# A change to a kernel

A Trainium2 kernel in raw Bass. Each change is traced through the code before it is run; then its result is given, and at the end why.

## The inputs

From the reference program:

~~~python
kernel_name = 'mk_metaformer_d1_conv_nchw512_r4_9f839a'
_drawn_inputs = setup_inputs
def setup_inputs(seed: int=0):
    np.random.seed(seed)
    _w = jnp.asarray
    def _rec_inputs():
        import jax
        import jax.numpy as jnp
        _gk = jax.random.key(seed)
        x = -0.0003957 + 1 * jax.random.normal(jax.random.fold_in(_gk, 1), (8, 128, 56, 56), jnp.float32)
        return x
    x = _rec_inputs()
    def _L0_conv_setup():
        import jax, jax.numpy as jnp
        import numpy as np
        KSZ = 7
        HEADS = 16
        DIM = 128
        key = jax.random.key(seed)
        k0, k1, k2, k3 = jax.random.split(key, 4)
        B, C, H, W = (8, DIM, 56, 56)
        x = jax.random.normal(k0, (B, C, H, W), jnp.float32)
        qkv_w = jax.random.normal(k1, (3 * C, C), jnp.float32) * 0.02
        rpb = jax.random.normal(k2, (HEADS, 2 * KSZ - 1, 2 * KSZ - 1), jnp.float32) * 0.02
        proj_w = jax.random.normal(k3, (C, C), jnp.float32) * 0.02
        proj_b = jnp.zeros((C,), jnp.float32)
        return {'x': x, 'qkv_w': qkv_w, 'rpb': rpb, 'proj_w': proj_w, 'proj_b': proj_b}
    _L0_conv_all = _L0_conv_setup()
    _L0_conv_in = {k: v for k, v in _L0_conv_all.items() if k in ('qkv_w', 'rpb', 'proj_w', 'proj_b')}
    del _L0_conv_all
    def _L0_ffn_setup():
        import jax, jax.numpy as jnp
        import numpy as np
        TOP_K = 2
        key = jax.random.key(seed)
        ks = jax.random.split(key, 6)
        B, T, C, E, H = (4, 1024, 128, 8, 512)
        x = jax.random.normal(ks[0], (B, T, C), dtype=jnp.float32)
        W_router = jax.random.normal(ks[1], (C, E), dtype=jnp.float32) * 0.02
        W1 = jax.random.normal(ks[2], (E, C, H), dtype=jnp.float32) * 0.02
        b1 = jnp.zeros((E, H), dtype=jnp.float32)
        W2 = jax.random.normal(ks[3], (E, H, C), dtype=jnp.float32) * 0.02
        b2 = jnp.zeros((E, C), dtype=jnp.float32)
        return {'x': x, 'W_router': W_router, 'W1': W1, 'b1': b1, 'W2': W2, 'b2': b2}
    _L0_ffn_all = _L0_ffn_setup()
    _L0_ffn_in = {k: v for k, v in _L0_ffn_all.items() if k in ('W_router', 'W1', 'b1', 'W2', 'b2')}
    del _L0_ffn_all
    return {'x': x, 'L0_conv_qkv_w': _L0_conv_in['qkv_w'], 'L0_conv_rpb': _L0_conv_in['rpb'], 'L0_conv_proj_w': _L0_conv_in['proj_w'], 'L0_conv_proj_b': _L0_conv_in['proj_b'], 'L0_ffn_W_router': _L0_ffn_in['W_router'], 'L0_ffn_W1': _L0_ffn_in['W1'], 'L0_ffn_b1': _L0_ffn_in['b1'], 'L0_ffn_W2': _L0_ffn_in['W2'], 'L0_ffn_b2': _L0_ffn_in['b2']}
def setup_inputs(seed=0):
    import zlib
    import numpy as np
    out = dict(_drawn_inputs(seed))
    spreads = {'L0_conv_proj_b': (0.0, 0.1), 'L0_ffn_b1': (0.0, 0.376), 'L0_ffn_b2': (0.0, 0.1)}
    factors = {'L0_conv_qkv_w': 5.569, 'L0_conv_rpb': 8.0, 'L0_conv_proj_w': 5.564}
    for name, (base, spread) in spreads.items():
        noise = np.random.default_rng([zlib.crc32(name.encode()), seed]).standard_normal(out[name].shape)
        drawn = base * np.exp(spread * noise) if base else spread * noise
        out[name] = jnp.asarray(drawn.astype(out[name].dtype))
    for name, factor in factors.items():
        out[name] = (out[name] * factor).astype(out[name].dtype)
    return out
~~~

## The kernel

This version passes the check below. Parts that the changes do not touch are left out, as marked.

~~~python
from contextlib import ExitStack
import numpy as np
import concourse.bass as bass
from concourse import mybir
FP32 = mybir.dt.float32
BF16 = mybir.dt.bfloat16
I32 = mybir.dt.int32
U32 = mybir.dt.uint32
ALU = mybir.AluOpType
ACT = mybir.ActivationFunctionType
AX = mybir.AxisListType
C, H, W = 128, 56, 56
HEADS, HD, KSZ = 16, 8, 7
IMG = H * W
TS = 4
KW = TS + KSZ - 1
NKEY = KW * KW
NQ = TS * TS
STRIP = TS * W
PAIR = 2 * STRIP
NSTRIP = H // TS
NPAIR = NSTRIP // 2
NTILE = W // TS
UNITS = NTILE // 2
UPP = 2 * UNITS
# ... lines 26 to 28 left out
HALF = 112
VW = 2 * 64 + 1
E, FF = 8, 512
TOK = 448
QT = 4
FC = FF // 128
LAG = 2
QRING = 4
MASKED = -1.0e30
# ... lines 38 to 43 stand in the diff
def inverse_root(v, ve, r, t, var, eps, chain, n):
    done = 0
    def step(instruction):
        nonlocal done
        done += 1
        instruction.then_inc(chain, 1)
        v.wait_ge(chain, (NEWTON_OPS - 1) * n + done)
    step(v.tensor_scalar(ve, var, eps, None, ALU.add))
    step(v.tensor_scalar(t.bitcast(I32), ve.bitcast(I32), 1, None, ALU.arith_shift_right))
    step(v.tensor_scalar(r.bitcast(I32), t.bitcast(I32), -1.0, float(0x5F3759DF), ALU.mult, ALU.add))
    for k in range(NEWTON_STEPS):
        step(v.tensor_tensor(t, r, r, ALU.mult))
        step(v.scalar_tensor_tensor(out=t, in0=t, scalar=-0.5, in1=ve, op0=ALU.mult, op1=ALU.mult))
        last = v.scalar_tensor_tensor(out=r, in0=t, scalar=1.5, in1=r, op0=ALU.add, op1=ALU.mult)
        if k < NEWTON_STEPS - 1:
            step(last)
    return last
def build(nc, x, qkv_w_t, rpb, proj_w_t, proj_b, w_router, w1, b1, w2, b2, cst, win, pick, out):
    B = x.shape[0]
    NTOK = B * IMG
    PAIRS = B * NPAIR
    CT = NTOK // TOK
    FIRST = LAG + 1 + (PAIRS - 1 - LAG - 1) % 2
    xv = x.rearrange("b c h w -> c b (h w)")
    ov = out.rearrange("b c h w -> c b (h w)")
    with ExitStack() as ctx:
# ... lines 70 to 75 left out
        v_rows = nc.dram_tensor("v_rows", (B * H, KW, NTILE, VW), FP32, kind="Internal").ap()
        x1 = nc.dram_tensor("x1", (C, NTOK), FP32, kind="Internal").ap()
        pad_rows = nc.dram_tensor("pad_rows", (HEADS, PADW * PADW), FP32, kind="Internal").ap()
        cst_sb = sb("cst_sb", [128, TURN + 128])
        ident = cst_sb[:, 0:128]
        fold = cst_sb[:, 128:128 + NQ]
        own = cst_sb[:, 128 + NQ:128 + NQ + 8]
        avg = cst_sb[:, 128 + NQ + 8:TURN]
        proj_w_sb = sb("proj_w_sb", [C, C])
        proj_b_sb = sb("proj_b_sb", [C, 1])
        sm = ExitStack()
        def asb(name, shape, dt=FP32):
            return sm.enter_context(nc.sbuf_tensor(name, shape, dt))
        qkv_w_sb = asb("qkv_w_sb", [C, 3 * C])
        bias = asb("bias", [128, 3, 3, 2, 2 * NKEY])
        kimg = asb("kimg", [C, IMG])
        qring = asb("qring", [C, QRING * 2 * STRIP])
        xin = asb("xin", [C, PAIR])
        xres = asb("xres", [C, 2, STRIP])
        qexp = asb("qexp", [C, 2, 2, NTILE, HEADS, NQ])
        vwin = asb("vwin", [NKEY, 2, NTILE, VW])
        xc = asb("xc", [C, PAIR])
        sq = asb("sq", [C, PAIR])
        xn = asb("xn", [C, PAIR])
        ve = asb("ve", [HALF, 4])
        rstd = asb("rstd", [HALF, 4])
        nt = asb("nt", [HALF, 4])
        wmask = asb("wmask", [128, 3, 3, NKEY])
# ... lines 104 to 122 stand in the diff
            v_in0 v_in1 s_done add_done max_done sub_done exp_done t_done t_out av_done rec_done orec_done om_done
            o_done o_out proj_done proj_out out_done xres_in0 xres_in1 x1_store0 x1_store1""".split()
        s = {n: sem(n) for n in names}
        with nc.Block() as block:
            def pairs(eng, body):
                for I in range(LAG):
                    body(I, None, I % 2)
                for I in range(LAG, FIRST):
                    body(I, I - LAG, I % 2)
                with eng.Fori(FIRST, PAIRS - 1, 2) as I:
                    body(I, I - LAG, FIRST % 2)
                    body(I + 1, I + 1 - LAG, 1 - FIRST % 2)
# ... lines 135 to 140 stand in the diff
                return nc.s_assert_within(value, low, high, skip_runtime_bounds_check_because="the loop's range bounds it")
            def krow(J, st):
                j = J % NPAIR
                if st == 0:
                    row = 2 * TS * j - 3 * ((j + NPAIR - 1) // NPAIR)
                else:
                    row = 2 * TS * j + TS - 3 - 3 * (j // (NPAIR - 1))
# ... lines 148 to 152 left out
            def _(sp):
                sp.dma_start(cst_sb[:], cst).then_inc(s["cst_in"], 16)
                sp.dma_start(qkv_w_sb[:], qkv_w_t).then_inc(s["w_in"], 16)
                sp.dma_start(proj_w_sb[:], proj_w_t).then_inc(s["w_in"], 16)
                sp.dma_start(proj_b_sb[:], proj_b).then_inc(s["w_in"], 16)
                def load_x(I):
                    b = I // NPAIR
                    src = bass.AP(x.tensor, b * (C * IMG) + (I % NPAIR) * PAIR, [[IMG, C], [1, PAIR]])
# ... lines 161 to 163 left out
                def store_v(I):
                    sp.wait_ge(s["v_out"], 2 * I + 2)
                    row = KW * NTILE * VW
                    at = I * (2 * TS * row)
                    for kc in range(KW):
                        dst = bass.AP(v_rows.tensor, at + (kc * NTILE + 1) * VW,
                                      [[VW, NTILE - 2], [row, 2 * TS], [1, VW]])
                        sp.dma_start(dst, vrow[kc + 1:kc + 1 + TS * (NTILE - 3) + 1:TS]).then_inc(s["v_store"], 16)
                    for t, c0 in ((0, 0), (NTILE - 1, W - KW)):
                        dst = bass.AP(v_rows.tensor, at + t * VW, [[NTILE * VW, KW], [row, 2 * TS], [1, VW]])
                        sp.dma_start(dst, vrow[c0:c0 + KW]).then_inc(s["v_store"], 16)
                def spread_q(J, par):
                    sp.wait_ge(s["q_out"], J + 1)
                    if isinstance(J, int) and J < 2:
                        sp.wait_ge(s["zeroed"], par + 1)
                    else:
                        sp.wait_ge(s["s_done"], UPP * (J - 1))
                    for h in range(HEADS):
                        sp.dma_start(qexp[h * HD:(h + 1) * HD, par, :, :, h, :].rearrange("p s t q -> p (s t) q"),
                                     qring[h * HD:(h + 1) * HD, bass.ds((J % QRING) * PAIR, PAIR)]
                                     .rearrange("p (t q) -> p t q", q=NQ)).then_inc(s[f"q_exp{par}"], 16)
                def windows(J, st, tail):
                    sp.wait_ge(s["v_store"], V_DMAS * (PAIRS if tail else J + 2))
                    if not (isinstance(J, int) and J == 0):
                        sp.wait_ge(s["av_done"], UPP * J - UPP + UNITS * (st + 1))
                    src = bass.AP(v_rows.tensor, ((J // NPAIR) * H + krow(J, st)) * (KW * NTILE * VW),
                                  [[NTILE * VW, NKEY], [1, NTILE * VW]])
                    sp.dma_start(vwin[:, st].rearrange("p t c -> p (t c)"), src).then_inc(s[f"v_in{st}"], 16)
                def load_res(J, st):
                    b = J // NPAIR
                    if not (isinstance(J, int) and J == 0):
                        sp.wait_ge(s[f"x1_store{st}"], 16 * J)
                    src = bass.AP(x.tensor, b * (C * IMG) + (J % NPAIR) * PAIR + st * STRIP, [[IMG, C], [1, STRIP]])
                    sp.dma_start(xres[:, st, :], src).then_inc(s[f"xres_in{st}"], 16)
                def store_x1(J, st):
                    sp.wait_ge(s["proj_out"], 2 * J + st + 1)
                    sp.dma_start(x1[:, bass.ds(J * PAIR + st * STRIP, STRIP)], xres[:, st, :])\
                        .then_inc(s[f"x1_store{st}"], 16)
                def body(I, J, par):
                    if I is not None and not (isinstance(I, int) and I == PAIRS - 1):
                        load_x(I + 1)
                    if J is None:
                        store_v(I)
                        if I == LAG - 1:
                            spread_q(0, 0)
# ... lines 209 to 230 stand in the diff
            @block.tensor
            def _(pe):
                pe.wait_ge(s["cst_in"], 16)
                pe.wait_ge(s["w_in"], 48)
                def turn():
                    pe.wait_ge(s["gath_in"], 16 * HEADS)
                    for blk in range(2):
                        mm = pe.matmul(bank[4 + blk][:, 0:GRUN], cst_sb[:, TURN:TURN + 128], gath[:, blk, 0:GRUN],
                                       start=True, stop=True)
                    mm.then_inc(s["turned"], 1)
                def a_mean(I):
# ... lines 242 to 249 stand in the diff
                    for n in range(4):
                        mm = pe.matmul(ps_a[0:HALF, n:n + 1], sq[:, n * HALF:(n + 1) * HALF], avg[:, 0:1],
                                       start=True, stop=True)
                    mm.then_inc(s["var_done"], 1)
                def a_spread(I):
                    pe.wait_ge(s["rs_done"], I + 1)
                    for n in range(4):
                        mm = pe.matmul(ps_a[:, n * HALF:(n + 1) * HALF], rstd[:, n:n + 1].to_broadcast([HALF, 128]),
                                       ident[0:HALF, 0:HALF], start=True, stop=True)
                    mm.then_inc(s["spread_done"], 1)
                def a_q(I):
                    pe.wait_ge(s["xn_done"], I + 1)
# ... lines 262 to 269 stand in the diff
                    for n in range(4):
                        r = 4 * half + n
# ... lines 272 to 283 stand in the diff
                    if m == 0:
                        pe.wait_ge(s[f"q_exp{par}"], 16 * HEADS * (J // 2 + 1))
                    if m >= 2 or not (isinstance(J, int) and J == 0):
                        pe.wait_ge(s["add_done"], UPP * J + m - 1)
                    base = krow(J, st) * W
                    for t in range(2):
                        tile = 2 * u + t
                        k0 = min(max(TS * tile - 3, 0), W - KW)
                        keys = bass.AP(kimg[:].tensor, base + k0, [list(kimg[:].ap[0]), [W, KW], [1, KW]])
                        for blk in range(2):
                            mm = pe.matmul(ps_s[m % 2][:, 2 * t + blk, :],
# ... lines 295 to 309 stand in the diff
                    if u == 0:
                        pe.wait_ge(s[f"v_in{st}"], 16 * J + 16)
                    if not (isinstance(n, int) and n < 2):
                        pe.wait_ge(s["om_done"], n - 1)
                    for t in range(2):
                        for blk in range(2):
# ... lines 316 to 335 stand in the diff
                    for m in range(UPP):
# ... lines 337 to 363 stand in the diff
                v.memset(qexp[:, 1].rearrange("p s t h q -> p (s t h q)"), 0.0).then_inc(s["zeroed"], 1)
                v.memset(vrow[:, :, 64:65], 1.0).then_inc(s["pad_zero"], 1)
                v.wait_ge(s["cst_in"], 16)
                def a_center(I):
                    v.wait_ge(s["mean_done"], I + 1)
                    v.tensor_tensor(xc[:], xin[:], ps_a[:, 0:PAIR],
                                    ALU.subtract).then_inc(s["xc_done"], 1)
                def a_rstd(I):
                    v.wait_ge(s["var_done"], I + 1)
                    inverse_root(v, ve[:], rstd[:], nt[:], ps_a[0:HALF, 0:4], 1e-6, s["newton"], I).then_inc(s["rs_done"], 1)
# ... lines 374 to 407 stand in the diff
                    for blk in range(2):
                        i = v.tensor_tensor(
                            om[:, m % 2, blk::2, :].rearrange("p t (h d) -> p t h d", d=HD),
                            ps_av[m % 2][:, blk::2, blk:blk + 64].rearrange("p t (h d) -> p t h d", d=HD),
                            orec[:, blk::2, :].unsqueeze(3).to_broadcast([128, 2, 8, HD]), ALU.mult)
                    i.then_inc(s["om_done"], 1)
                def add_res(J, st):
# ... lines 415 to 421 stand in the diff
                    v.wait_ge(s["win_in"], 16 * 8)
                    for rt in range(3):
                        for ct in range(3):
                            for t in range(2):
                                tt = (0 if t == 0 else 1, 1, 1 if t == 0 else 2)[ct]
                                for blk in range(2):
                                    o_r, o_c = 6 - 3 * rt, 6 - 3 * tt
                                    i = v.tensor_tensor(
                                        bias[:, rt, ct, t, blk * NKEY:(blk + 1) * NKEY].rearrange("p (a b) -> p a b", b=KW),
                                        bank[4 + blk][:, 0:GW * PADW].rearrange("p (a b) -> p a b", b=PADW)[:, o_r:o_r + KW, o_c:o_c + KW],
                                        wmask[:, rt, tt].rearrange("p (a b) -> p a b", b=KW), ALU.add)
                            i.then_inc(s["bias_done"], 1)
                def body(I, J, par):
                    for m in range(UPP):
                        st, u = divmod(m, UNITS)
                        if J is not None:
# ... lines 438 to 461 stand in the diff
                g.wait_ge(s["pad_zero"], 2)
                g.dma_start(pad[:, 3:3 + RPB, 3:3 + RPB], rpb).then_inc(s["rpb_in"], 16)
                g.wait_ge(s["rpb_in"], 16)
                g.dma_start(pad_rows, pad[:].rearrange("h a b -> h (a b)")).then_inc(s["pad_out"], 16)
                for h in range(8):
                    g.dma_start(wmask[h * NQ:(h + 1) * NQ], win).then_inc(s["win_in"], 16)
                g.wait_ge(s["pad_out"], 16)
                for blk in range(2):
                    for h in range(8):
# ... lines 471 to 486 stand in the diff
                def a_square(I):
                    a.wait_ge(s["xc_done"], I + 1)
                    a.activation(sq[:], xc[:], ACT.Square).then_inc(s["sq_done"], 1)
                def a_q(I, par):
# ... lines 491 to 493 left out
                    for st in range(2):
                        dst = bass.AP(qring[:].tensor, (I % QRING) * PAIR + st * STRIP,
                                      [list(qring[:].ap[0]), [TS, TS], [NQ, NTILE], [1, TS]])
                        i = a.activation(dst, ps_a[:, st * STRIP:(st + 1) * STRIP]
                                         .rearrange("p (r t c) -> p r t c", r=TS, c=TS), ACT.Copy,
                                         scale=float(HD) ** -0.5)
                    i.then_inc(s["q_out"], 1)
                def a_k(I):
                    a.wait_ge(s["k_done"], I + 1)
                    at = within(I % NPAIR, 0, NPAIR - 1) * PAIR
                    a.activation(kimg[:, bass.ds(at, PAIR)], ps_a[:, 0:PAIR], ACT.Copy).then_inc(s["k_out"], 1)
                def a_v(I, half):
# ... lines 506 to 508 left out
                            a.wait_ge(s["pad_zero"], 2)
                        else:
                            a.wait_ge(s["v_store"], V_DMAS * I)
                    for blk in range(2):
                        i = a.activation(vrow[:, 4 * half:4 * half + 4, 65 * blk:65 * blk + 64],
# ... lines 514 to 526 stand in the diff
                        a.wait_ge(s["av_done"], n - 1)
                    a.activation(prt[:, m % 2].rearrange("p a q -> p (a q)"), ps_t[m % 2][0:NKEY, :], ACT.Copy)\
# ... lines 529 to 556 stand in the diff
        w2h = sb("w2h", [128, E * FC, C], BF16)
        w2l = sb("w2l", [128, E * FC, C], BF16)
        stage = sb("stage", [128, E * FF])
        wr_sb = sb("wr_sb", [C, E])
        b1_sb = sb("b1_sb", [128, E * FC])
        b2_sb = sb("b2_sb", [C, E])
# ... lines 563 to 566 left out
        xt = sb("xt", [C, 2, TOK])
        cc = sb("cc", [C, TOK])
        cq = sb("cq", [C, TOK])
        cn = sb("cn", [C, TOK])
        cnh = sb("cnh", [C, 2, TOK], BF16)
        cnl = sb("cnl", [C, 2, TOK], BF16)
# ... lines 573 to 577 left out
        at = sb("at", [HALF, QT, 8], U32)
# ... lines 579 to 591 left out
        ps_h = [bank[i] for i in (0, 1)]
        ps_y = [bank[i] for i in (3, 4)]
        ps_w = bank[5]
        ps_n = bank[6]
        ps_b = bank[7]
# ... lines 597 to 602 left out
        with nc.Block() as block:
# ... lines 604 to 614 left out
            assert CT % 2 == 0 and CT >= 8
            @block.sync
            def _(sp):
                sp.dma_start(stage[:].rearrange("p (e f) -> p e f", e=E), w1.rearrange("e c f -> c e f"))\
                    .then_inc(s["wc_in1"], 16)
                for dst, src in ((wr_sb, w_router), (b1_sb, b1), (b2_sb, b2), (pick_f, pick)):
# ... lines 621 to 623 left out
                def body(c, par, nxt):
# ... lines 625 to 630 left out
                    dst = bass.AP(out.tensor, b * (C * IMG) + (c % (IMG // TOK)) * TOK, [[IMG, C], [1, TOK]])
# ... lines 632 to 634 left out
                sp.dma_start(stage[:].rearrange("p (g c) -> p g c", c=C), w2.rearrange("e (f p) c -> p (e f) c", p=128))\
# ... lines 636 to 644 left out
            def _(pe):
# ... lines 646 to 650 left out
                def var(c, par):
                    pe.wait_ge(s["c_cq"], c + 1)
                    for n in range(QT):
                        mm = pe.matmul(ps_n[0:HALF, n:n + 1], cq[:, n * HALF:(n + 1) * HALF], avg[:, 0:1],
                                       start=True, stop=True)
                    mm.then_inc(s["c_var"], 1)
                def spread(c, par):
                    pe.wait_ge(s["c_r"], c + 1)
                    for n in range(QT):
                        mm = pe.matmul(ps_n[:, n * HALF:(n + 1) * HALF], cr[:, n:n + 1].to_broadcast([HALF, 128]),
                                       ident[0:HALF, 0:HALF], start=True, stop=True)
                    mm.then_inc(s["c_spread"], 1)
                def logit(c, par):
                    pe.wait_ge(s["c_n"], c + 1)
                    for n in range(QT):
                        mm = pe.matmul(ps_n[0:HALF, n * E:(n + 1) * E], cn[:, n * HALF:(n + 1) * HALF], wr_sb[:],
                                       start=True, stop=True)
                    mm.then_inc(s["c_logit"], 1)
                def part_t(c, par):
# ... lines 670 to 672 left out
                    for n in range(QT):
                        mm = pe.transpose(ps_b[:].bitcast(BF16)[0:3 * E, n * HALF:(n + 1) * HALF],
                                          parts[:, n].rearrange("p a e -> p (a e)"), ident_b[0:HALF, 0:HALF])
                    mm.then_inc(s["c_pt"], 1)
                PRO = {MEAN: mean, VAR: var, SPREAD: spread, LOGIT: logit, PARTT: part_t}
                def first(c, par, k):
# ... lines 679 to 685 left out
                    for a_, b_, st, sp_ in ((w1h, cnh, True, False), (w1h, cnl, False, False), (w1l, cnh, False, True)):
                        mm = pe.matmul(o[:, 0:TOK], a_[:, w], b_[:, par, :], start=st, stop=sp_)
                    mm.then_inc(s["h_pre"], 1)
                def second(c, par, k):
                    K = STEPS * c + k
                    e, f = divmod(k, FC)
# ... lines 692 to 695 left out
                    for n, (a_, b_) in enumerate(((w2h, hh), (w2h, hl), (w2l, hh))):
                        mm = pe.matmul(ps_y[e % 2][:, 0:TOK], a_[:, k, :], b_[:, r, :], start=(f == 0 and n == 0),
                                       stop=(f == FC - 1 and n == 2))
                    mm.then_inc(s["y_done"], 1)
# ... lines 700 to 723 left out
            def _(v):
# ... lines 725 to 727 left out
                v.tensor_tensor(w1l[:], stage[:], w1h[:], ALU.subtract).then_inc(s["split1"], 1)
                v.wait_ge(s["c_small"], 64)
                v.tensor_copy(pick_b[:], pick_f[:])
                v.tensor_copy(ident_b[:], ident)
                def center(c, par):
                    v.wait_ge(s["c_mean"], c + 1)
                    v.tensor_tensor(cc[:], xt[:, par, :], ps_n[:, 0:TOK], ALU.subtract).then_inc(s["c_cc"], 1)
# ... lines 735 to 740 left out
                def split(c, par):
# ... lines 742 to 746 left out
                    v.tensor_tensor(cnl[:, par, :], cn[:], cnh[:, par, :], ALU.subtract).then_inc(s["c_nl"], 1)
                def sort(c, par):
# ... lines 749 to 756 left out
                    for n in range(QT):
                        i = v.max_index(at[:, n], top[:, n], lg[:, n])
                    i.then_inc(s["c_route"], 1)
                    v.tensor_tensor(gap[:], top[:, :, 1], top[:, :, 0], ALU.subtract).then_inc(s["c_gap"], 1)
                    v.wait_ge(s["c_route"], route + 2)
                    v.tensor_copy(atf[:], at[:, :, 0:2]).then_inc(s["c_route"], 1)
                def combine(c, par):
                    route = ROUTE * c
                    done = 3
                    def link(i):
                        nonlocal done
                        done += 1
                        i.then_inc(s["c_route"], 1)
                        v.wait_ge(s["c_route"], route + done)
                    v.wait_ge(s["c_eg"], c + 1)
                    link(v.tensor_scalar(gap[:], eg[:], 1.0, None, ALU.add))
                    link(v.reciprocal(share[:, :, 0], gap[:]))
                    link(v.tensor_tensor(share[:, :, 1], share[:, :, 0], eg[:], ALU.mult))
                    for j in range(2):
                        link(v.tensor_tensor(hot[:, j], order[:].unsqueeze(1).to_broadcast([HALF, QT, E]),
                                             atf[:, :, j:j + 1].to_broadcast([HALF, QT, E]), ALU.is_equal))
                        link(v.tensor_tensor(hot[:, j], hot[:, j],
                                             share[:, :, j:j + 1].to_broadcast([HALF, QT, E]), ALU.mult))
                    link(v.tensor_tensor(comb[:], hot[:, 0], hot[:, 1], ALU.add))
                    for j in range(2):
                        link(v.tensor_copy(parts[:, :, j], comb[:]))
                        link(v.tensor_tensor(comb[:], comb[:], parts[:, :, j], ALU.subtract))
                    assert done == ROUTE
                    v.tensor_copy(parts[:, :, 2], comb[:]).then_inc(s["c_parts"], 1)
                PRO = {MEAN: center, VAR: rstd_, SPREAD: norm, SPREAD + 1: split, LOGIT: sort, LOGIT + 4: combine}
                def hidden(c, par, k):
# ... lines 788 to 794 left out
                    v.tensor_tensor(hl[:, r, :], hf[:, r, :], hh[:, r, :], ALU.subtract).then_inc(s["h_l"], 1)
# ... lines 796 to 811 left out
                def prologue():
# ... lines 813 to 818 left out
                    v.tensor_tensor(w2l[:].rearrange("p g c -> p (g c)"), stage[:], w2h[:].rearrange("p g c -> p (g c)"),
                                    ALU.subtract).then_inc(s["split2"], 1)
                tiles(v, prologue, body)
            @block.gpsimd
            def _(g):
# ... lines 824 to 837 left out
            def _(a):
# ... lines 839 to 841 left out
                def exp_gap(c, par):
                    a.wait_ge(s["c_gap"], c + 1)
                    a.activation(eg[:], gap[:], ACT.Exp).then_inc(s["c_eg"], 1)
                def comb_out(c, par):
# ... lines 846 to 848 left out
                    a.activation(combt[:, par, :], ps_b[:].bitcast(BF16)[0:3 * E, 0:TOK], ACT.Copy).then_inc(s["c_combt"], 1)
# ... lines 850 to 857 left out
                def weight_out(c, par, e):
# ... lines 859 to 862 left out
                    a.activation(wb[:, e % 2, :], ps_w[:, 0:TOK], ACT.Copy).then_inc(s["w_out"], 1)
# ... lines 864 to 875 left out
def constants():
    p = np.arange(128)
    ident = np.eye(128)
    fold = (p[:, None] % NQ == np.arange(NQ)).astype(np.float32)
    own = (p[:, None] // NQ == np.arange(8)).astype(np.float32)
    avg = np.full((128, 128), 1.0 / C)
    turn = (p[:, None] // NQ == p // NQ) & (p[:, None] % NQ == NQ - 1 - p % NQ)
    cst = np.concatenate([ident, fold, own, avg, turn], 1).astype(np.float32)
    win = np.full((TS, TS, 3, 3, KW, KW), MASKED, np.float32)
# ... lines 885 to 887 left out
    for qr in range(TS):
        for qc in range(TS):
# ... lines 890 to 893 left out
    pick = np.zeros((3 * E, E, 128), np.float32)
    for r in range(3 * E):
        pick[r, r % E] = 1.0
    return cst, win.reshape(NQ, 3, 3, NKEY), pick.reshape(3 * E, E * 128)
def kernel(x, L0_conv_qkv_w, L0_conv_rpb, L0_conv_proj_w, L0_conv_proj_b, L0_ffn_W_router, L0_ffn_W1, L0_ffn_b1,
# ... lines 899 to 901 left out
    cst, win, pick = constants()
    x = np.ascontiguousarray(x)
    arrays = {
# ... lines 905 to 908 left out
        "proj_b": np.ascontiguousarray(L0_conv_proj_b).reshape(C, 1),
# ... lines 910 to 923 left out
~~~

## The check

Each version is built for the chip and then run in the instruction-level simulator with its race detector on. The run must end, and the outputs must be finite and agree with the reference within bounds. A version can fail by a data race, a semaphore race, a deadlock, NaN or inf, wrong values, a read of memory that it has not written, or a refusal by the build. The simulator fills memory that was never written with NaN and refuses most reads of bytes that still belong to an earlier tile.

## Change 1, to the kernel above

~~~diff
--- before.py
+++ after.py
@@ -38,6 +38,8 @@
 TURN = 128 + NQ + 8 + 128
 GRUN = (GW - 1) * PADW + GW
 ROUTE = 15
+L_T, L_V, L_P, L_F = 3, 4, 5, 6
+RING = 4
 V_DMAS = 16 * (KW + 2)
 NEWTON_STEPS = 3
 NEWTON_OPS = 3 + 3 * NEWTON_STEPS
@@ -104,19 +106,19 @@
         gath = asb("gath", [128, 2, GW * PADW])
         pad = asb("pad", [HEADS, PADW, PADW])
         vrow = asb("vrow", [W, 2 * TS, VW])
-        sc = asb("sc", [128, 2, 4, NKEY])
-        mx = asb("mx", [128, 2, 4])
-        pr = asb("pr", [128, 2, 4, NKEY])
+        sc = asb("sc", [128, RING, 4, NKEY])
+        mx = asb("mx", [128, RING, 4])
+        pr = asb("pr", [128, RING, 4, NKEY])
         prt = asb("prt", [NKEY, 2, 4, 128])
         rec = asb("rec", [128, 4])
         orec = asb("orec", [128, 4, 8])
         om = asb("om", [128, 2, 4, 64])
-        osb = asb("osb", [C, STRIP])
+        osb = asb("osb", [C, 2, STRIP])
         bank = [ps(f"bank{i}", [128, 512]) for i in range(8)]
         ps_s = [bank[i][:, 0:4 * NKEY].rearrange("p (a k) -> p a k", a=4) for i in (0, 1)]
         ps_t = [bank[i] for i in (2, 3)]
         ps_av = [bank[i][:, 0:4 * 65].rearrange("p (a k) -> p a k", a=4) for i in (4, 5)]
-        ps_o = bank[6][:, 0:STRIP]
+        ps_o = [bank[6][:, st * STRIP:(st + 1) * STRIP] for st in range(2)]
         ps_a = bank[7]
         names = """w_in cst_in rpb_in pad_out gath_in turned win_in bias_done zeroed pad_zero x_in mean_done xc_done sq_done
             var_done newton rs_done spread_done xn_done q_done q_out k_done k_out v_done v_out v_store q_exp0 q_exp1
@@ -135,6 +137,19 @@
                 body(PAIRS - 1, PAIRS - 1 - LAG, (PAIRS - 1) % 2)
                 for J in range(PAIRS - LAG, PAIRS):
                     body(None, J, J % 2)
+            def ring(m, par):
+                assert 2 * UPP % RING == 0
+                return (UPP * par + m) % RING
+            def back(J, m, par, d):
+                return (J, m - d, par) if m >= d else (J - 1, m - d + UPP, 1 - par)
+            def reached(J, m, d):
+                return m >= d or not (isinstance(J, int) and J == 0)
+            EVICT, PROJECT = UNITS + L_F, UNITS + L_F + 1
+            def strip_ends(J, m, par, d):
+                if (m - d) % UNITS or not reached(J, m, d):
+                    return None
+                Jp, mp, _ = back(J, m, par, d)
+                return Jp, mp // UNITS
             def within(value, low, high):
                 if isinstance(value, int):
                     return value
@@ -209,22 +224,23 @@
                             windows(0, 0, False)
                         return
                     tail = I is None
-                    windows(J, 1, tail and J == PAIRS - 1)
-                    load_res(J, 0)
-                    if not (isinstance(J, int) and J == 0):
-                        store_x1(J - 1, 1)
-                    load_res(J, 1)
                     more = not (isinstance(J, int) and J == PAIRS - 1)
                     if more:
                         spread_q(J + 1, 1 - par)
+                    for st in range(2):
+                        if not (isinstance(J, int) and J == 0):
+                            store_x1(J - 1, st)
+                        load_res(J, st)
+                        if st == 0:
+                            windows(J, 1, tail and J == PAIRS - 1)
                     if I is not None:
                         store_v(I)
-                    store_x1(J, 0)
                     if more:
                         windows(J + 1, 0, tail)
                 load_x(0)
                 pairs(sp, body)
-                store_x1(PAIRS - 1, 1)
+                for st in range(2):
+                    store_x1(PAIRS - 1, st)
                 sp.wait_ge(s["v_store"], V_DMAS * PAIRS)
                 for st in range(2):
                     sp.wait_ge(s[f"x1_store{st}"], 16 * PAIRS)
@@ -242,8 +258,6 @@
                     pe.wait_ge(s["x_in"], 16 * I + 16)
                     if not (isinstance(I, int) and I == 0):
                         pe.wait_ge(s["v_out"], 2 * I)
-                    if not (isinstance(I, int) and I <= LAG):
-                        pe.wait_ge(s["proj_out"], 2 * (I - LAG) - 1)
                     pe.matmul(ps_a[:, 0:PAIR], avg, xin[:], start=True, stop=True).then_inc(s["mean_done"], 1)
                 def a_var(I):
                     pe.wait_ge(s["sq_done"], I + 1)
@@ -262,8 +276,6 @@
                     pe.matmul(ps_a[:, 0:PAIR], qkv_w_sb[:, 0:C], xn[:], start=True, stop=True).then_inc(s["q_done"], 1)
                 def a_k(I):
                     pe.wait_ge(s["q_out"], I + 1)
-                    if not (isinstance(I, int) and I <= LAG):
-                        pe.wait_ge(s["proj_out"], 2 * (I - LAG))
                     pe.matmul(ps_a[:, 0:PAIR], qkv_w_sb[:, C:2 * C], xn[:], start=True, stop=True).then_inc(s["k_done"], 1)
                 def a_v(I, half):
                     pe.wait_ge(*((s["v_out"], 2 * I + 1) if half else (s["k_out"], I + 1)))
@@ -272,12 +284,9 @@
                         mm = pe.matmul(ps_a[0:W, n * C:(n + 1) * C], xn[:, r * W:(r + 1) * W],
                                        qkv_w_sb[:, 2 * C:3 * C], start=True, stop=True)
                     mm.then_inc(s["v_done"], 1)
-                def proj(J, st, done, count):
-                    pe.wait_ge(s[done], count)
+                def proj(J, st):
                     pe.wait_ge(s["o_out"], 2 * J + st + 1)
-                    if not (isinstance(J, int) and J == 0 and st == 0):
-                        pe.wait_ge(s["proj_out"], 2 * J + st)
-                    pe.matmul(ps_a[:, 0:STRIP], proj_w_sb[:], osb[:], start=True, stop=True)\
+                    pe.matmul(ps_o[st], proj_w_sb[:], osb[:, st], start=True, stop=True)\
                         .then_inc(s["proj_done"], 1)
                 def scores(J, m, par):
                     st, u = divmod(m, UNITS)
@@ -295,15 +304,15 @@
                                            qexp[:, par, st, tile, 8 * blk:8 * blk + 8, :].rearrange("p h q -> p (h q)"),
                                            keys, start=True, stop=True)
                     mm.then_inc(s["s_done"], 1)
-                def transposes(J, m):
+                def transposes(J, m, par):
                     n = UPP * J + m
                     pe.wait_ge(s["exp_done"], n + 1)
                     if not (isinstance(n, int) and n < 2):
                         pe.wait_ge(s["t_out"], n - 1)
                     for k in range(4):
-                        mm = pe.transpose(ps_t[m % 2][0:NKEY, k * 128:(k + 1) * 128], pr[:, m % 2, k, :], ident)
+                        mm = pe.transpose(ps_t[m % 2][0:NKEY, k * 128:(k + 1) * 128], pr[:, ring(m, par), k, :], ident)
                     mm.then_inc(s["t_done"], 1)
-                def weigh(J, m):
+                def weigh(J, m, par):
                     n = UPP * J + m
                     st, u = divmod(m, UNITS)
                     pe.wait_ge(s["t_out"], n + 1)
@@ -316,20 +325,18 @@
                             mm = pe.matmul(ps_av[m % 2][:, 2 * t + blk, :], prt[:, m % 2, 2 * t + blk, :],
                                            vwin[:, st, 2 * u + t, 64 * blk:64 * blk + 65], start=True, stop=True)
                     mm.then_inc(s["av_done"], 1)
-                def fold_heads(J, m):
+                def fold_heads(J, m, par):
                     n = UPP * J + m
                     st, u = divmod(m, UNITS)
                     pe.wait_ge(s["om_done"], n + 1)
-                    if u == 0 and not (isinstance(n, int) and n < UNITS):
-                        pe.wait_ge(s["o_out"], 2 * J + st)
+                    if u == 0 and not (isinstance(J, int) and J == 0):
+                        pe.wait_ge(s["proj_out"], 2 * J + st - 1)
                     for t in range(2):
-                        mm = pe.matmul(ps_o[:, (2 * u + t) * NQ:(2 * u + t + 1) * NQ],
+                        mm = pe.matmul(ps_o[st][:, (2 * u + t) * NQ:(2 * u + t + 1) * NQ],
                                        om[:, m % 2, 2 * t:2 * t + 2, :].rearrange("p b c -> p (b c)"), fold,
                                        start=True, stop=True)
                     mm.then_inc(s["o_done"], 1)
                 A_STEPS = {0: a_mean, 1: a_var, 3: a_spread, 4: a_q, 6: a_k, 8: lambda I: a_v(I, 0), 10: lambda I: a_v(I, 1)}
-                def back(J, m, d):
-                    return (J, m - d) if m >= d else (J - 1, m - d + UPP)
                 def body(I, J, par):
                     if J is not None:
                         pe.wait_ge(s["k_out"], J + 2 if not isinstance(J, int) else min(J + 2, PAIRS))
@@ -337,27 +344,22 @@
                         st, u = divmod(m, UNITS)
                         if J is not None:
                             scores(J, m, par)
-                            for d, step in ((2, transposes), (3, weigh), (4, fold_heads)):
-                                if m >= d or not (isinstance(J, int) and J == 0):
-                                    step(*back(J, m, d))
+                            for d, step in ((L_T, transposes), (L_V, weigh), (L_F, fold_heads)):
+                                if reached(J, m, d):
+                                    step(*back(J, m, par, d))
                         if I is not None and m in A_STEPS:
                             A_STEPS[m](I)
                         if J is None and I == LAG - 1 and m == UPP - 1:
                             turn()
-                        if J is not None and u == 5 and not (isinstance(J, int) and J == 0 and st == 0):
-                            Jp, sp_ = (J, 0) if st == 1 else (J - 1, 1)
-                            if I is None:
-                                proj(Jp, sp_, "v_out", 2 * PAIRS)
-                            else:
-                                proj(Jp, sp_, *(("q_out", I + 1) if m == 5 else ("v_out", 2 * I + 2)))
+                        if J is not None and strip_ends(J, m, par, PROJECT):
+                            proj(*strip_ends(J, m, par, PROJECT))
                 pairs(pe, body)
-                J = PAIRS
-                for m in range(4):
-                    for d, step in ((2, transposes), (3, weigh), (4, fold_heads)):
-                        Jb, mb = back(J, m, d)
-                        if Jb < J:
-                            step(Jb, mb)
-                proj(PAIRS - 1, 1, "v_out", 2 * PAIRS)
+                for m in range(L_F + 2):
+                    for d, step in ((L_T, transposes), (L_V, weigh), (L_F, fold_heads)):
+                        if m < d:
+                            step(*back(PAIRS, m, PAIRS % 2, d))
+                    if strip_ends(PAIRS, m, PAIRS % 2, PROJECT):
+                        proj(*strip_ends(PAIRS, m, PAIRS % 2, PROJECT))
             @block.vector
             def _(v):
                 v.memset(qexp[:, 0].rearrange("p s t h q -> p (s t h q)"), 0.0).then_inc(s["zeroed"], 1)
@@ -374,34 +376,41 @@
                 def a_norm(I):
                     v.wait_ge(s["spread_done"], I + 1)
                     v.tensor_tensor(xn[:], xc[:], ps_a[:, 0:PAIR], ALU.mult).then_inc(s["xn_done"], 1)
-                def add_bias(J, m):
+                def add_bias(J, m, par):
                     st, u = divmod(m, UNITS)
                     n = UPP * J + m
                     v.wait_ge(s["s_done"], n + 1)
+                    if reached(J, m, RING):
+                        v.wait_ge(s["exp_done"], n - RING + 1)
                     ct = 0 if u == 0 else (2 if u == UNITS - 1 else 1)
                     rt = row_type(J, st)
                     bo = bias_at(rt, ct)
-                    v.tensor_tensor(sc[:, m % 2].rearrange("p a k -> p (a k)"),
+                    v.tensor_tensor(sc[:, ring(m, par)].rearrange("p a k -> p (a k)"),
                                     bank[m % 2][:, 0:4 * NKEY], bo, ALU.add).then_inc(s["add_done"], 1)
                 def bias_at(rt, ct):
                     flat = bias[:].rearrange("p r c t k -> p (r c t k)")
                     n = 2 * 2 * NKEY
                     return flat[:, bass.ds(rt * (3 * n) + ct * n, n)]
-                def maxima(J, m):
+                def maxima(J, m, par):
                     n = UPP * J + m
                     v.wait_ge(s["add_done"], n + 1)
-                    v.tensor_reduce(mx[:, m % 2], sc[:, m % 2], AX.X, ALU.max).then_inc(s["max_done"], 1)
-                def pick(J, m):
+                    v.tensor_reduce(mx[:, ring(m, par)], sc[:, ring(m, par)], AX.X, ALU.max).then_inc(s["max_done"], 1)
+                def sums(J, m, par):
                     n = UPP * J + m
                     v.wait_ge(s["av_done"], n + 1)
+                    both = bank[4 + m % 2][:, 64:64 + 2 * 130].rearrange("p (t c) -> p t c", t=2)
+                    if not (isinstance(n, int) and n < 1):
+                        v.wait_ge(s["orec_done"], n)
+                    v.reciprocal(rec[:].rearrange("p (t b) -> p t b", t=2), both[:, :, 0:2]).then_inc(s["rec_done"], 1)
+                def own_head(J, m, par):
+                    n = UPP * J + m
+                    v.wait_ge(s["rec_done"], n + 1)
                     if not (isinstance(n, int) and n < 1):
                         v.wait_ge(s["om_done"], n)
-                    pairs_of = bank[4 + m % 2][:, 64:64 + 2 * 130].rearrange("p (t c) -> p t c", t=2)
-                    sums = pairs_of[:, :, 0:2]
-                    v.reciprocal(rec[:].rearrange("p (t b) -> p t b", t=2), sums).then_inc(s["rec_done"], 1)
-                    v.wait_ge(s["rec_done"], n + 1)
                     v.tensor_tensor(orec[:], own.unsqueeze(1).to_broadcast([128, 4, 8]),
                                     rec[:].unsqueeze(2).to_broadcast([128, 4, 8]), ALU.mult).then_inc(s["orec_done"], 1)
+                def pick(J, m, par):
+                    n = UPP * J + m
                     v.wait_ge(s["orec_done"], n + 1)
                     if not (isinstance(n, int) and n < 2):
                         v.wait_ge(s["o_done"], n - 1)
@@ -415,7 +424,7 @@
                     v.wait_ge(s["proj_done"], 2 * J + st + 1)
                     v.wait_ge(s[f"xres_in{st}"], 16 * J + 16)
                     at = xres[:, st, :]
-                    v.scalar_tensor_tensor(out=at, in0=ps_a[:, 0:STRIP], scalar=proj_b_sb[:, 0:1], in1=at,
+                    v.scalar_tensor_tensor(out=at, in0=ps_o[st], scalar=proj_b_sb[:, 0:1], in1=at,
                                            op0=ALU.add, op1=ALU.add).then_inc(s["proj_out"], 1)
                 def bias_tables():
                     v.wait_ge(s["turned"], 1)
@@ -438,24 +447,27 @@
                             if isinstance(J, int) and J == 0 and m == 0:
                                 bias_tables()
                                 v.wait_ge(s["bias_done"], 9)
-                            if m >= 2 or not (isinstance(J, int) and J == 0):
-                                v.wait_ge(s["exp_done"], UPP * J + m - 1)
-                            add_bias(J, m)
-                            maxima(J, m)
-                            if m >= 3 or not (isinstance(J, int) and J == 0):
-                                Jb, mb = (J, m - 3) if m >= 3 else (J - 1, m - 3 + UPP)
-                                pick(Jb, mb)
+                            old = back(J, m, par, L_P) if reached(J, m, L_P) else None
+                            if old:
+                                sums(*old)
+                            add_bias(J, m, par)
+                            if old:
+                                own_head(*old)
+                            maxima(J, m, par)
+                            if old:
+                                pick(*old)
                         if I is not None and m in A_STEPS:
                             A_STEPS[m](I)
-                        if J is not None and u == 5 and not (isinstance(J, int) and J == 0 and st == 0):
-                            Jp, sp_ = (J, 0) if st == 1 else (J - 1, 1)
-                            add_res(Jp, sp_)
+                        if J is not None and strip_ends(J, m, par, PROJECT):
+                            add_res(*strip_ends(J, m, par, PROJECT))
                 A_STEPS = {0: a_center, 1: a_rstd, 3: a_norm}
                 pairs(v, body)
-                J = PAIRS
-                for m in range(3):
-                    pick(J - 1, m - 3 + UPP)
-                add_res(PAIRS - 1, 1)
+                for m in range(L_F + 2):
+                    if m < L_P:
+                        for step in (sums, own_head, pick):
+                            step(*back(PAIRS, m, PAIRS % 2, L_P))
+                    if strip_ends(PAIRS, m, PAIRS % 2, PROJECT):
+                        add_res(*strip_ends(PAIRS, m, PAIRS % 2, PROJECT))
             @block.gpsimd
             def _(g):
                 g.memset(pad[:], 0.0).then_inc(s["pad_zero"], 1)
@@ -471,16 +483,16 @@
                         run = GRUN
                         src = bass.AP(pad_rows.tensor, (8 * blk + h) * PADW * PADW, [[PADW, TS], [1, TS], [1, run]])
                         g.dma_start(gath[h * NQ:(h + 1) * NQ, blk, 0:run], src).then_inc(s["gath_in"], 16)
-                def subtract(J, m):
+                def subtract(J, m, par):
                     n = UPP * J + m
                     g.wait_ge(s["max_done"], n + 1)
-                    g.tensor_tensor(sc[:, m % 2], sc[:, m % 2], mx[:, m % 2].unsqueeze(2).to_broadcast([128, 4, NKEY]),
+                    g.tensor_tensor(sc[:, ring(m, par)], sc[:, ring(m, par)], mx[:, ring(m, par)].unsqueeze(2).to_broadcast([128, 4, NKEY]),
                                     ALU.subtract).then_inc(s["sub_done"], 1)
                 def body(I, J, par):
                     for m in range(UPP):
                         st, u = divmod(m, UNITS)
                         if J is not None:
-                            subtract(J, m)
+                            subtract(J, m, par)
                 pairs(g, body)
             @block.scalar
             def _(a):
@@ -514,13 +526,13 @@
                                          ps_a[0:W, :].rearrange("p (n c) -> p n c", n=4)[:, :, 64 * blk:64 * blk + 64],
                                          ACT.Copy)
                     i.then_inc(s["v_out"], 1)
-                def exps(J, m):
+                def exps(J, m, par):
                     n = UPP * J + m
                     a.wait_ge(s["sub_done"], n + 1)
-                    if not (isinstance(n, int) and n < 2):
-                        a.wait_ge(s["t_done"], n - 1)
-                    a.activation(pr[:, m % 2], sc[:, m % 2], ACT.Exp).then_inc(s["exp_done"], 1)
-                def t_evict(J, m):
+                    if reached(J, m, RING):
+                        a.wait_ge(s["t_done"], n - RING + 1)
+                    a.activation(pr[:, ring(m, par)], sc[:, ring(m, par)], ACT.Exp).then_inc(s["exp_done"], 1)
+                def t_evict(J, m, par):
                     n = UPP * J + m
                     a.wait_ge(s["t_done"], n + 1)
                     if not (isinstance(n, int) and n < 2):
@@ -529,28 +541,30 @@
                         .then_inc(s["t_out"], 1)
                 def o_evict(J, st):
                     a.wait_ge(s["o_done"], UPP * J + UNITS * (st + 1))
-                    if not (isinstance(J, int) and J == 0 and st == 0):
-                        a.wait_ge(s["proj_done"], 2 * J + st)
-                    a.activation(osb[:].rearrange("p (r t c) -> p r t c", r=TS, c=TS),
-                                 ps_o.rearrange("p (t r c) -> p r t c", t=NTILE, r=TS), ACT.Copy)\
+                    if not (isinstance(J, int) and J == 0):
+                        a.wait_ge(s["proj_done"], 2 * J + st - 1)
+                    a.activation(osb[:, st].rearrange("p (r t c) -> p r t c", r=TS, c=TS),
+                                 ps_o[st].rearrange("p (t r c) -> p r t c", t=NTILE, r=TS), ACT.Copy)\
                         .then_inc(s["o_out"], 1)
                 def body(I, J, par):
                     for m in range(UPP):
                         st, u = divmod(m, UNITS)
                         if J is not None:
-                            if m >= 2 or not (isinstance(J, int) and J == 0):
-                                t_evict(*((J, m - 2) if m >= 2 else (J - 1, m - 2 + UPP)))
-                            if u == 4 and not (isinstance(J, int) and J == 0 and st == 0):
-                                o_evict(*((J, 0) if st == 1 else (J - 1, 1)))
+                            if reached(J, m, L_T):
+                                t_evict(*back(J, m, par, L_T))
+                            if strip_ends(J, m, par, EVICT):
+                                o_evict(*strip_ends(J, m, par, EVICT))
                         if I is not None and m in A_STEPS:
                             A_STEPS[m](*((I, par) if m == 4 else (I,)))
                         if J is not None:
-                            exps(J, m)
+                            exps(J, m, par)
                 A_STEPS = {0: a_square, 4: a_q, 6: a_k, 8: lambda I: a_v(I, 0), 10: lambda I: a_v(I, 1)}
                 pairs(a, body)
-                for m in range(2):
-                    t_evict(PAIRS - 1, m - 2 + UPP)
-                o_evict(PAIRS - 1, 1)
+                for m in range(L_F + 2):
+                    if m < L_T:
+                        t_evict(*back(PAIRS, m, PAIRS % 2, L_T))
+                    if strip_ends(PAIRS, m, PAIRS % 2, EVICT):
+                        o_evict(*strip_ends(PAIRS, m, PAIRS % 2, EVICT))
         sm.close()
         w1h = sb("w1h", [C, E * FF], BF16)
         w1l = sb("w1l", [C, E * FF], BF16)
~~~

### Trace

1. Hunks in order.
- Constants: L_T/V/P/F = 3/4/5/6, RING = 4.
- Buffers: `sc`, `mx` and `pr` get four slots, `osb` gets two. `ps_o` becomes two 224-column halves of bank 6.
- Helpers: `ring`, `back`, `reached`, `strip_ends`, EVICT = 13, PROJECT = 14.
- SP: the order of spread_q, x1 stores, residual loads and windows changes.
- PE: the `proj_out` waits leave a_mean and a_k. proj writes `ps_o[st]` instead of bank 7. fold_heads waits `proj_out` in place of `o_out`. Lags and tail change.
- DVE: add_bias gains an `exp_done` wait, pick splits into sums, own_head and pick, add_res reads `ps_o[st]`, and the tail changes.
- GpSimd: slot indices.
- ACT: exps waits on distance 4, o_evict is per strip, and the tail changes.

2. Ring slots. n = 14J + m, and 14 mod 4 = 2, so n mod 4 = (2(J%2) + m) mod 4, which `ring` gives if par is J's parity. par is I%2 and LAG = 2, so the parities agree. PAIRS = 56 and FIRST = 3, so the loop's first pair is J = 1 with par 1. After the loop J = 53, 54, 55 have 1, 0, 1. The tail's `back(PAIRS, m, 0, d)` gives par 1 for J = 55. Slots agree everywhere.

3. Slot reuse. add_bias n waits `exp_done >= n-3`, so exps n-4 is complete, and with it the subtract and maxima that touched that slot. exps n waits `t_done >= n-3`, so transposes n-4 has read `pr`. For J = 0, m < 4 there is no earlier user. `prt` and `om` keep two slots, with `av_done >= n-1` and `o_done >= n-1` as before. These close.

4. The reciprocal chain. sums n waits `orec_done >= n`, so the previous reader of `rec` is done. own_head waits `rec_done >= n+1` and `om_done >= n`. pick waits `orec_done >= n+1`. Each same-engine dependence has its semaphore. weigh n+2 in the same bank waits `om_done >= n+1`, which also covers sums n.

5. strip_ends. EVICT fires at m = 13 for (J, 0) and at m = 6 for (J-1, 1). PROJECT fires at m = 0 for (J-1, 0) and at m = 7 for (J-1, 1). The last fold of strip 0 (unit 6) is at m = 12, and that of strip 1 (unit 13) at m = 5 of the next pair. Each eviction follows its fold, and each projection its eviction. In the tail, PE runs m = 0..7: proj(55, 0) at 0, fold(55, 13) at 5, proj(55, 1) at 7. ACT evicts (55, 1) at m = 6. Counts match.

6. Could it deadlock? fold(J, 0) at PE m = 6 waits `proj_out >= 2J-1`, met by add_res(J-1, 0) at DVE m = 0. fold(J, 7) at m = 13 waits 2J, met at DVE m = 7. sums n-5 at DVE step n needs weigh n-5, one PE step earlier. That needs t_evict n-5, two ACT steps earlier. weigh n-4 needs pick n-6, one DVE step earlier. Every dependence points backwards in steps.

7. SP. spread_q(J+1) waits `s_done >= 14J`, met once J-1's scores end. windows(J, 1) waits `av_done >= 14J`, met at PE m = 3 and needed at m = 11, and it is issued before store_x1(J-1, 1), which completes around m = 7. windows(J+1, 0) waits 14J+7, met at m = 10. load_res(J, st) follows the store's completion through `x1_store{st} >= 16*J`. No cycle appears.

8. Bank 7 after the removed waits. proj no longer writes it, nor does add_res read it. The remaining A steps are chained by `sq_done`, `rs_done`, `xn_done`, `v_out`, `q_out` and `k_out`. The removed waits are not missed.

9. Bytes of bank 6. fold (J, st) waits `proj_out >= 2J+st-1`: strip 0 of J = 1 waits 1, the add_res of (0, 0), and strip 1 waits 2. So each half is free when its own fold begins. osb[st] is reused after `proj_done >= 2J+st-1`, the same strip of the previous pair. By bytes this closes.

10. By bank it needs another look: both halves, columns 0..223 and 224..447, lie in one 2 KiB bank across all 128 partitions. The Trainium skill's PSUM page says that accesses by two different engines to one bank and quadrant collide even at disjoint columns, and that guarding must go by bank. Is ACT's eviction of one half ordered against PE's folds into the other? At J = 1, o_evict(1, 0) waits `o_done >= 21`, then reads `ps_o[0]`. PE's next bank-6 write is fold(1, 7) at m = 13, which waits `om_done >= 22` and `proj_out >= 2`. Neither includes `o_out`, which the old code awaited at u == 0.

11. Does an indirect chain supply the order? om_done 22 comes from pick(1, 7), after weigh(1, 7), after t_out 22, issued on ACT at m = 10. o_evict(1, 0) is issued on ACT at m = 13, after t_evict(1, 10). The first ACT signal behind it that later folds need is exps(1, 13) or t_evict(1, 11). Folds of units 7 to 10 are therefore not placed after the eviction by any wait. fold(1, 7) can be issued straight behind the fold that releases the eviction, up to the scores, transposes and weigh between them.

12. The same question for strip 1: o_evict(J-1, 1) at ACT m = 6 reads columns 224..447, while fold(J, 0) on PE at m = 6 writes columns 0..15. The fold waits `om_done >= 14J+1` and `proj_out >= 2J-1`, neither behind that eviction. This is unordered as well.

13. DVE against PE: proj(J, 0) at m = 0 of the next pair releases add_res(J, 0), a read of bank 6. fold(J, 9) at PE m = 1 waits for pick(J, 9), which DVE issues at m = 0 before add_res. So that write into the other half may run during the read. In the tail no scores stand between them, only transposes and weigh.

14. Other matters. `start=True` on every matmul of bank 6 clears has_written bits but no data, and no group accumulates there, so values survive. `proj_w_sb` and `osb` are legal SBUF inputs, and DVE takes one PSUM input in add_res. `sc` and `pr` grow by 3200 bytes per partition each and `osb` by 896, well under the space left by the printed buffers.

15. Weighing: semaphores, slots, tails and values close. The unclosed fault is bank 6 shared by two strips, with PE writes unordered against ACT's and DVE's reads. The missing order holds on every pair. If conflicts are counted only on actual overlap, timing decides, which leaves some chance of a pass. The forecast is a PSUM bank conflict, reported as a data race, during the first pairs.

Verdict before the run: it fails with a data race (chance of passing: 27 in 100).

### Result

The version failed with a data race.

~~~text
PsumBankConflict: PSUM bank conflict (core 0): Activation READ(bank6) and the earlier PE WRITE(bank6) both use PSUM bank 6, partitions 0-31, and nothing orders them: the earlier instruction is PE instruction #215 and engine Activation is only synchronized with PE instructions through #209.
Prior Instruction I-1133 :  PE Matmult out=[dt.float32@bank6_set+240:[[512, 128], [1, 16]]] in=[dt.float32@cst_sb_set+128:[[408, 128], [1, 16]], dt.float32@om_set+384:[[512, 128], [1, 128]]] start_tensor_calc=True stop_tensor_calc=True tile_size=(128, 128) tile_position=(0, 0)  update:S[o_done]++1
Current Instruction I-5398 : ACT Activation wait:S[o_done]>=7 out=[dt.float32@osb_set:[[448, 128], [1, 224]]] in=[dt.float32@bank6_set:[[512, 128], [4, 4], [16, 14], [1, 4]], 0, 1, 0] func=ActivationFunctionType.Copy  update:S[o_out]++1
~~~

## Trying a fix

Steps 10 to 13 found it: the read is `o_evict(0, 0)`, waiting `o_done` 7; PE #215 at `bank6_set+240` is `fold_heads(0, 7)`, tile 1 of strip 1. Folds must await the other strip's eviction, then its `add_res`. `fold_heads` serves both; no spare bank is printed.

~~~diff
--- before.py
+++ after.py
@@ -330,6 +330,6 @@
                     st, u = divmod(m, UNITS)
                     pe.wait_ge(s["om_done"], n + 1)
-                    if u == 0 and not (isinstance(J, int) and J == 0):
-                        pe.wait_ge(s["proj_out"], 2 * J + st - 1)
+                    if u in (0, 2) and not (isinstance(n, int) and n < UNITS):
+                        pe.wait_ge(s["o_out" if u == 0 else "proj_out"], 2 * J + st)
                     for t in range(2):
                         mm = pe.matmul(ps_o[st][:, (2 * u + t) * NQ:(2 * u + t + 1) * NQ],
~~~

Unit 0 now follows the previous strip's eviction; unit 2, the first fold after that strip's `proj`, follows its `add_res`. The dropped count is implied by the preceding strip's unit 2. New waits could deadlock, but the eviction stands in the same step behind this step's transposes, and `add_res` one step earlier, so the order closes, tail included. ACT and DVE reads are ordered through `o_done`. A second fault hidden behind the early stop remains the main risk. Chance of passing: 84 in 100.

The patched version passed the check.

The run confirms that the patched waits satisfy the race detector and that nothing stalls; the patched version was not run on a chip. The patch cures the fault. It gives up the overlap of a strip's folds with the other strip's eviction and `add_res`. Between the two readers, `o_done` puts an eviction behind the previous strip's `add_res`; an `add_res` follows its own strip's eviction through `o_out` and `proj_done`. The two halves, the lags and the ring of four stay. No run tested the unit 0 and unit 2 waits apart.

## Why change 1 failed

The PSUM page's rule decides: order accesses of two engines by bank and quadrant, not by address. Before the change `fold_heads` had the order from `o_out` at `u == 0`, and `add_res` read bank 7. On a chip the skill page measures TensorE writes against ScalarE reads of one bank and quadrant as a collision with wrong read data, even at disjoint columns, if they overlap in time; not run here.

The trace in hindsight. Step 10 decided it: same bank, disjoint columns, lost `o_out` wait. The message shows the same pairing one pair earlier, at J = 0.

Step 11 is false in "Folds of units 7 to 10 are therefore not placed after the eviction by any wait". `proj(1, 0)` on PE at m = 0 of the next pair waits `o_out` >= 3, and fold(1, 9) is issued at m = 1. Only units 7 and 8 are unordered with that eviction.

The message settles step 15's doubt: its complaint is that "nothing orders them". The pairs of steps 12 and 13 were not reported. The patched version orders both: unit 0's fold waits for the eviction, and unit 2's for the `add_res`. In step 12, fold(J, 0) writes columns 0..31, since it covers two tiles; the conflict is the same. Step 6 is false in "Every dependence points backwards in steps": `add_bias` n waits for scores n, and `add_res` for `proj`, in the same step. Those waits run from PE towards DVE, GpSimd and ACT, so no cycle follows. Step 14's space remark rested partly on left-out lines.

To carry over. When a change splits one PSUM bank between two buffers by columns, check that the accesses of any two engines to that bank in one quadrant, reads as well as writes, are ordered whichever half they touch, and what each removed wait had ordered.
